# A change to a kernel

A Trainium2 kernel in raw Bass. Each change is traced through the code before it is run; then its result is given, and at the end why.

## The inputs

From the reference program:

~~~python
kernel_name = 'mk_xattn_ffn_d1_seqx_r8_1d4a5e'
~~~

The reference program's inputs, by name, type and shape:

~~~text
x: float32 [4, 256, 128]
ctx_768: float32 [4, 512, 96]
L0_xattn_Wq: float32 [128, 1024]
L0_xattn_Wk: float32 [96, 1024]
L0_xattn_Wv: float32 [96, 1024]
L0_xattn_Wo: float32 [1024, 128]
L0_xattn_bo: float32 [128]
L0_ffn_router_w: float32 [8, 128]
L0_ffn_router_b: float32 [8]
L0_ffn_w1: float32 [8, 128, 512]
L0_ffn_b1: float32 [8, 512]
L0_ffn_w2: float32 [8, 512, 128]
L0_ffn_b2: float32 [8, 128]
L0_ffn_gamma: float32 [128]
L0_ffn_beta: float32 [128]
~~~

## The kernel

This version passes the check below. Parts that the changes do not touch are left out, as marked.

~~~python
from contextlib import ExitStack
import concourse.bass as bass
from concourse import mybir
ALU = mybir.AluOpType
ACT = mybir.ActivationFunctionType
F32 = mybir.dt.float32
# ... lines 7 to 18 stand in the diff
    PAIRS = H // 2
    UNITS = B * PAIRS
# ... lines 21 to 28 stand in the diff
    with ExitStack() as ctx:
        def sb(name, shape, dt=F32):
            return ctx.enter_context(nc.sbuf_tensor(name, shape, dt))
        def bank(name):
            return ctx.enter_context(nc.psum_tensor(name, [P, 512], F32))
# ... lines 34 to 41 stand in the diff
        w1_sb = sb("w1_sb", [D, F])
        w2_sb = sb("w2_sb", [P, FC, D])
        b1_sb = sb("b1_sb", [P, FC])
        rows = sb("rows", [P, 4, D])
# ... lines 46 to 54 stand in the diff
        xn = sb("xn", [P, NT, D])
        values = sb("values", [P, KT, INNER])
        probs = sb("probs", [P, 4, NK])
        probsT = sb("probsT", [P, 2, 2, KT, NQ])
        negmax = sb("negmax", [P, 2, 4])
# ... lines 60 to 66 stand in the diff
        ve2, rs2 = sb("ve2", [P, TT]), sb("rs2", [P, TT])
        st3, mv3 = sb("st3", [P, TT, 6]), sb("mv3", [P, TT, 2])
        ve3, rs3 = sb("ve3", [P, TT]), sb("rs3", [P, TT])
        carrier2, carrier3 = sb("carrier2", [P, 1]), sb("carrier3", [P, 1])
        credits = sb("credits", [P, 4])
# ... lines 72 to 80 left out
        out_sb = sb("out_sb", [P, NT, D])
        score_bank = [bank(f"score_bank{i}") for i in range(4)]
        ptr_bank = bank("ptr_bank")
# ... lines 84 to 101 stand in the diff
        ptr_kept = sem("ptr_kept")
        pv_done, attn_kept, wo_done = sem("pv_done"), sem("attn_kept"), sem("wo_done")
        ln2_stats, ln2_aggr, ln2_eps, ln2_rstd = (sem(s) for s in ("ln2_stats", "ln2_aggr", "ln2_eps", "ln2_rstd"))
        t_made, tb2_made = sem("t_made"), sem("tb2_made")
        ffn_done = sem("ffn_done")
        ffn_kept = sem("ffn_kept")
        y_made, ln3_stats, ln3_aggr, ln3_eps, ln3_rstd = (sem(s) for s in ("y_made", "ln3_stats", "ln3_aggr", "ln3_eps", "ln3_rstd"))
        wo_kept = sem("wo_kept")
        x2b_made, yg_made = sem("x2b_made"), sem("yg_made")
        out_made, stored = sem("out_made"), sem("stored")
        tail_hid = sem("tail_hid")
        tail_relu = [sem("tail_relu_act"), sem("tail_relu_dve")]
        def cols(b, n):
            return slice(b * n, b * n + n) if isinstance(b, int) else bass.ds(b * n, n)
        def after(b):
            return nc.s_assert_within(b + 1, 1, B - 1,
                                      skip_runtime_bounds_check_because="used only where b < B - 1")
        def before(b):
            return (b * (B - 1)) // B
        def when(eng, holds, cond, emit):
            if holds:
                emit()
            else:
                with eng.If(cond()):
                    emit()
# ... lines 127 to 157 stand in the diff
            sp.wait_ge(stored, 16 * (B - 1 + TT))
        @block.gpsimd
        def _(pool):
            nc.gpsimd.memset(ident[:, :], 0.0).then_inc(consts_made, 1)
            nc.gpsimd.memset(neghalf[:, :], -0.5).then_inc(consts_made, 1)
            nc.gpsimd.memset(eps[:, :], EPS).then_inc(consts_made, 1)
# ... lines 164 to 184 stand in the diff
                return row.unsqueeze(1).to_broadcast([P, TT, D])
            with pool.Fori(0, B) as b:
                pool.wait_ge(ln2_aggr, b * TT + TT)
                nc.gpsimd.tensor_tensor(ve2[:, :], mv2[:, :, 1], eps[:, 0:TT], ALU.add).then_inc(ln2_eps, 1)
                pool.wait_ge(ln2_eps, b + 1)
                nc.gpsimd.tensor_tensor(rs2[:, :], ve2[:, :], neghalf[:, 0:TT], ALU.pow).then_inc(ln2_rstd, 1)
                nc.gpsimd.tensor_tensor(x2b[:, :, :], x2[:, :, :], per_tile(beta_b), ALU.add).then_inc(x2b_made, 1)
                pool.wait_ge(t_made, b * TT + TT)
                nc.gpsimd.tensor_tensor(tb2[:, :, :], t_sb[:, :, :], per_tile(b2_b), ALU.add).then_inc(tb2_made, 1)
                pool.wait_ge(ln3_aggr, b * TT + TT)
                nc.gpsimd.tensor_tensor(ve3[:, :], mv3[:, :, 1], eps[:, 0:TT], ALU.add).then_inc(ln3_eps, 1)
                pool.wait_ge(ln3_eps, b + 1)
# ... lines 197 to 218 stand in the diff
                nc.scalar.activation(probs[:, i, :], score_bank[i][:, :], ACT.Exp, bias=negmax[:, par, i:i + 1],
                                     accum_out=den[:, par, i:i + 1]).then_inc(exped, 1)
            def keep_transposed(n, par, i):
                h, qt = i // QT, i % QT
# ... lines 223 to 226 left out
            def keep_tT(fb):
                act.wait_ge(ffn_done, fb * 4 + 1)
                nc.scalar.activation(tT[:, :], pv_bank[:, 0:NQ], ACT.Copy).then_inc(ffn_kept, 1)
            def keep_hidden(fb, k):
                act.wait_ge(ffn_done, fb * 4 + 2 + k)
                for j in range(2):
                    c = 2 * k + j
# ... lines 234 to 260 stand in the diff
                    par, nxt = p % 2, (p + 1) % 2
                    n = b * (4 * PAIRS) + 4 * p
# ... lines 263 to 277 stand in the diff
                nc.scalar.activation(hid[:, c, :], score_bank[c][:, 0:NQ], ACT.Relu,
                                     bias=b1_sb[:, c:c + 1]).then_inc(tail_relu[0], 1)
        @block.vector
        def _(dve):
            def stats(st, mv, src, tiles, s_stats, s_aggr, base, carrier=None):
                for k, t in enumerate(tiles):
                    nc.vector.bn_stats(st[:, t, :], src[:, t, :]).then_inc(s_stats, 1)
                for k, t in enumerate(tiles):
                    if isinstance(base, int):
                        dve.wait_ge(s_stats, base + k + 1)
                    elif k == 0:
                        dve.wait_ge(s_stats, base + len(tiles))
                        nc.vector.memset(carrier[:, :], 0.0)
                    nc.vector.bn_aggr(mv[:, t, :], st[:, t, :]).then_inc(s_aggr, 1)
            def apply_norm(dst, src, mv, rs, t, s_made):
                nc.vector.tensor_scalar(dst[:, t, :], src[:, t, :], mv[:, t, 0:1], rs[:, t:t + 1],
# ... lines 294 to 313 stand in the diff
                                        negate=True).then_inc(maxed, 1)
            def row_rden(n, par, i):
                dve.wait_ge(exped, n + 1)
                nc.vector.reciprocal(rden[:, par, i:i + 1], den[:, par, i:i + 1]).then_inc(rden_made, 1)
            def row_norm(n, par, i):
                dve.wait_ge(rden_made, n + 1)
                nc.vector.tensor_scalar(probs[:, i, :], probs[:, i, :], rden[:, par, i:i + 1], None,
                                        ALU.mult).then_inc(normed, 1)
# ... lines 322 to 324 left out
            def residual(fb):
# ... lines 326 to 329 left out
                nc.vector.tensor_tensor(x2[:, :, :], wo_bank[:, 0:NQ].rearrange("p (t d) -> p t d", t=TT), xr,
                                        ALU.add).then_inc(wo_kept, 1)
                dve.wait_ge(wo_kept, fb + 2)
                stats(st2, mv2, x2, range(TT), ln2_stats, ln2_aggr, fb * TT, carrier2)
            def norm2(fb):
# ... lines 335 to 345 stand in the diff
                dve.wait_ge(ln3_rstd, fb + 1)
                for t in range(TT):
                    nc.vector.scalar_tensor_tensor(out=yg[:, t, :], in0=y_sb[:, t, :], scalar=mv3[:, t, 0:1],
                                                   in1=gamma_b, op0=ALU.subtract, op1=ALU.mult).then_inc(yg_made, 1)
                dve.wait_ge(x2b_made, fb + 1)
                for t in range(TT):
                    dve.wait_ge(yg_made, fb * TT + t + 1)
                    o = out_sb[:, fb * TT + t, :] if isinstance(fb, int) else \
                        out_sb[:, bass.ds(fb * TT + t, 1), :].rearrange("p t d -> p (t d)")
                    nc.vector.scalar_tensor_tensor(out=o, in0=yg[:, t, :], scalar=rs3[:, t:t + 1],
                                                   in1=x2b[:, t, :], op0=ALU.mult, op1=ALU.add).then_inc(out_made, 1)
# ... lines 357 to 397 stand in the diff
                        def scores_part():
                            if i:
# ... lines 400 to 404 left out
                        if i == 0:
                            row_norm(n + 3, par, 3)
                            if p == 1:
                                when(dve, False, lambda: b > 0, lambda: residual(before(b)))
# ... lines 409 to 419 stand in the diff
            residual(B - 1)
            norm2(B - 1)
            for c in range(1, FC, 2):
# ... lines 423 to 429 stand in the diff
            def three(dst, w, m, start=True):
                (w_hi, w_lo), (m_hi, m_lo) = w, m
# ... lines 432 to 462 stand in the diff
                                              ident[:, :])
                ins.then_inc(transposed, 1)
            def times_values(p, par, key_tiles):
                for kt in key_tiles:
                    for h in range(2):
                        c = (2 * p + h) * DH
                        ins = nc.tensor.matmul(pv_bank[h * DH:h * DH + DH, 0:NQ], values[:, kt, c:c + DH],
# ... lines 470 to 472 left out
            def out_project(p, par):
                for t in range(TT):
                    ins = nc.tensor.matmul(wo_bank[:, t * D:t * D + D], attnT[:, par, t * P:t * P + P],
# ... lines 476 to 478 left out
            def ffn_piece(k, fb):
                if k == 0:
                    pe.wait_ge(t_made, fb * TT + TT)
                    for t in range(TT):
                        ins = nc.tensor.transpose(pv_bank[:, t * P:t * P + P], t_sb[:, t, :], ident[:, :])
                elif k < 3:
                    pe.wait_ge(ffn_kept, fb * 4 + 4 + k)
                    for j in range(2):
                        c = 2 * (k - 1) + j
                        ins = nc.tensor.matmul(pv_bank[:, j * NQ:j * NQ + NQ], w1_sb[:, c * P:c * P + P], tT[:, :],
                                               start=True, stop=True)
                else:
                    pe.wait_ge(ffn_kept, fb * 4 + 4 + 3)
                    for t in range(TT):
                        for c in range(FC):
# ... lines 494 to 526 stand in the diff
                for p in range(PAIRS):
                    par, nxt = p % 2, (p + 1) % 2
                    u = b * PAIRS + p
                    n = b * (4 * PAIRS) + 4 * p
                    for i in range(4):
# ... lines 532 to 546 stand in the diff
                                if p >= 4:
                                    pe.wait_ge(ffn_kept, b * 4 + p - 3)
# ... lines 549 to 580 stand in the diff
            out_project(PAIRS - 1, 1)
            ffn_piece(0, B - 1)
            pe.wait_ge(ffn_kept, B * 4 + 1)
# ... lines 584 to 586 left out
            for c in range(FC):
                pe.wait_ge(tail_relu[c % 2], c // 2 + 1)
                for t in range(TT):
                    ins = nc.tensor.matmul(pv_bank[:, t * D:t * D + D], hid[:, c, t * P:t * P + P], w2_sb[:, c, :],
                                           start=(c == 0 and t == 0), stop=(c == FC - 1), skip_group_check=True)
            ins.then_inc(ffn_done, 1)
def kernel(x, ctx_768, L0_xattn_Wq, L0_xattn_Wk, L0_xattn_Wv, L0_xattn_Wo, L0_xattn_bo,
           L0_ffn_router_w, L0_ffn_router_b, L0_ffn_w1, L0_ffn_b1, L0_ffn_w2, L0_ffn_b2,
           L0_ffn_gamma, L0_ffn_beta):
    import numpy as np
    import concourse.bacc as bacc
# ... lines 598 to 610 stand in the diff
        "w1": np.asarray(L0_ffn_w1)[0],
        "b1T": np.asarray(L0_ffn_b1)[0].reshape(-1, P).T,
# ... lines 613 to 625 left out
~~~

## The check

Each version is built for the chip and then run in the instruction-level simulator with its race detector on. The run must end, and the outputs must be finite and agree with the reference within bounds. A version can fail by a data race, a semaphore race, a deadlock, NaN or inf, wrong values, a read of memory that it has not written, or a refusal by the build. The simulator fills memory that was never written with NaN and refuses most reads of bytes that still belong to an earlier tile. The race detector takes semaphore waits and drains, with what follows from them, as order. Queue order serves between TensorE's matmuls and transposes, except in the row-tile case below; on another engine it does not order a compute instruction's write after an earlier compute instruction's read, whatever the distance. It also counts as data races, when nothing orders them, two engines on one PSUM bank and 32-partition quadrant, reads included; two matmuls from different row tiles of one tiling mode into one bank and quadrant; and two Pool instructions in which different Q7 cores both read or both write the same 16 partitions, the cores being counted from each operand's start partition. A wait on an engine's compute instruction covers its earlier compute instructions. Most reads of SBUF or PSUM bytes last written under another tensor's name are refused, padding included.

## Change 1, to the kernel above

~~~diff
--- before.py
+++ after.py
@@ -7,12 +7,13 @@
 F32R = mybir.dt.float32r
 AX_X = mybir.AxisListType.X
 EPS = 1e-5
-def xattn_ffn_kernel(nc, x, ctxT, WqT, WkT, Wv, Wo, bo, w1, b1T, w2, b2, gamma, beta, out):
+def xattn_ffn_kernel(nc, x, ctxT, Wq, Wk, Wv, Wo, bo, w1, b1T, w2, b2, gamma, beta, out):
     P = 128
     N, D = x.shape
     C, NKB = ctxT.shape
-    DH, H, _ = WqT.shape
-    INNER = H * DH
+    INNER = Wq.shape[1]
+    DH = 64
+    H = INNER // DH
     F = w1.shape[1]
     B = 4
     NQ, NK = N // B, NKB // B
@@ -21,8 +22,7 @@
     QT, KT, TT = NQ // P, NK // P, NQ // P
     NT = N // P
     FC = F // P
-    GH = 4
-    GT = 4
+    LN_GROUPS = ((0, 2), (2, 6), (6, 8))
     HALF = INNER // 2
     SCALE = DH ** -0.5
     assert D == P and NK == 512 and QT == 2 and KT == 4 and FC == 4 and PAIRS == 8 and C <= P
@@ -34,8 +34,8 @@
         def sem(name):
             return ctx.enter_context(nc.semaphore(name))
         x_sb = sb("x_sb", [P, NT, D])
-        wqT_sb = sb("wqT_sb", [DH, H, D])
-        wkT_sb = sb("wkT_sb", [DH, H, C])
+        wq_sb = sb("wq_sb", [D, INNER])
+        wk_sb = sb("wk_sb", [C, INNER])
         ctx_sb = sb("ctx_sb", [C, NKB])
         wv_sb = sb("wv_sb", [C, INNER])
         wo_sb = sb("wo_sb", [P, PAIRS, D])
@@ -46,9 +46,12 @@
         bo_b, b2_b, gamma_b, beta_b = (rows[:, k, :] for k in range(4))
         ctx_hi, ctx_lo = sb("ctx_hi", [C, NKB], F32R), sb("ctx_lo", [C, NKB], F32R)
         wv_hi, wv_lo = sb("wv_hi", [C, INNER], F32R), sb("wv_lo", [C, INNER], F32R)
-        a_hi, a_lo = sb("a_hi", [D, H, C], F32R), sb("a_lo", [D, H, C], F32R)
+        wq_hi, wq_lo = sb("wq_hi", [D, INNER], F32R), sb("wq_lo", [D, INNER], F32R)
+        wk_hi, wk_lo = sb("wk_hi", [C, INNER], F32R), sb("wk_lo", [C, INNER], F32R)
         xnT_hi, xnT_lo = sb("xnT_hi", [D, N], F32R), sb("xnT_lo", [D, N], F32R)
-        t_hi, t_lo = sb("t_hi", [C, 2, 2 * NQ], F32R), sb("t_lo", [C, 2, 2 * NQ], F32R)
+        q_hh = sb("q_hh", [P, 2, 2, NQ], F32R)
+        k_hl = sb("k_hl", [P, 2, 2, NK], F32R)
+        q_lo = sb("q_lo", [P, 2, NQ], F32R)
         cv_hi = [sb(f"cv_hi{h}", [C, NK], F32R) for h in range(2)]
         cv_lo = [sb(f"cv_lo{h}", [C, NK], F32R) for h in range(2)]
         ident = sb("ident", [P, P])
@@ -60,7 +63,7 @@
         den = sb("den", [P, 2, 4])
         rden = sb("rden", [P, 2, 4])
         attnT = sb("attnT", [P, 2, NQ])
-        neghalf, eps = sb("neghalf", [P, GT]), sb("eps", [P, GT])
+        neghalf, eps = sb("neghalf", [P, NT]), sb("eps", [P, NT])
         st1, mv1 = sb("st1", [P, NT, 6]), sb("mv1", [P, NT, 2])
         ve1, rs1 = sb("ve1", [P, NT]), sb("rs1", [P, NT])
         st2, mv2 = sb("st2", [P, TT, 6]), sb("mv2", [P, TT, 2])
@@ -84,18 +87,22 @@
         pv_bank = bank("pv_bank")
         proj_bank = bank("proj_bank")
         wo_bank = bank("wo_bank")
-        ld_x, ld_wqk, ld_ctx, ld_wv = sem("ld_x"), sem("ld_wqk"), sem("ld_ctx"), sem("ld_wv")
+        ld_x0, ld_x1, ld_wq, ld_wk, ld_wv = sem("ld_x0"), sem("ld_x1"), sem("ld_wq"), sem("ld_wk"), sem("ld_wv")
+        ld_ctx0, ld_ctx1 = sem("ld_ctx0"), sem("ld_ctx1")
         ld_wo, ld_ffn, ld_rows = sem("ld_wo"), sem("ld_ffn"), sem("ld_rows")
         ld_cv = [sem("ld_cv0"), sem("ld_cv1")]
         consts_made = sem("consts_made")
         ctx_hi_made, ctx_lo_made = sem("ctx_hi_made"), sem("ctx_lo_made")
         ctx_rest = sem("ctx_rest")
+        wk_hi_made, wk_lo_made = sem("wk_hi_made"), sem("wk_lo_made")
+        wq_hi_made, wq_lo_made = sem("wq_hi_made"), sem("wq_lo_made")
         wv_hi_made, wv_lo_made = sem("wv_hi_made"), sem("wv_lo_made")
-        a_done, a_hi_made, a_lo_made = sem("a_done"), sem("a_hi_made"), sem("a_lo_made")
+        w_rest = sem("w_rest")
         ln1_stats, ln1_aggr, ln1_eps, ln1_rstd = sem("ln1_stats"), sem("ln1_aggr"), sem("ln1_eps"), sem("ln1_rstd")
         xn_made, xT_done, xT_hi_made, xT_lo_made = sem("xn_made"), sem("xT_done"), sem("xT_hi_made"), sem("xT_lo_made")
         xbo_made = sem("xbo_made")
-        proj_done, t_hi_made, t_lo_made = sem("proj_done"), sem("t_hi_made"), sem("t_lo_made")
+        q_done, q_hi_made, q_lo_made, q_doubled = sem("q_done"), sem("q_hi_made"), sem("q_lo_made"), sem("q_doubled")
+        k_done, k_hi_made, k_lo_made = sem("k_done"), sem("k_hi_made"), sem("k_lo_made")
         v_done, v_kept = sem("v_done"), sem("v_kept")
         scored, maxed, exped = sem("scored"), sem("maxed"), sem("exped")
         rden_made, normed, transposed = sem("rden_made"), sem("normed"), sem("transposed")
@@ -127,31 +134,51 @@
         block = ctx.enter_context(nc.Block())
         @block.sync
         def _(sp):
-            sp.dma_start(x_sb[:, :, :], x.rearrange("(t p) d -> p t d", p=P)).then_inc(ld_x, 16)
+            xt = x.rearrange("(t p) d -> p t d", p=P)
+            sp.dma_start(x_sb[:, 0:TT, :], xt[:, 0:TT, :]).then_inc(ld_x0, 16)
+            sp.dma_start(wk_sb[:, :], Wk).then_inc(ld_wk, 16)
             sp.dma_start(wv_sb[:, :], Wv).then_inc(ld_wv, 16)
+            sp.dma_start(x_sb[:, TT:NT, :], xt[:, TT:NT, :]).then_inc(ld_x1, 16)
+            def double_queries(u, par):
+                sp.wait_ge(q_hi_made, u + 1)
+                for h in range(2):
+                    src, dst = slice(h * DH, h * DH + DH), slice(DH - h * DH, P - h * DH)
+                    sp.dma_start(q_hh[dst, par, h, :].bitcast(F32), q_hh[src, par, h, :].bitcast(F32)).then_inc(q_doubled, 16)
+            def move_context(half, bb):
+                for dst, src in ((cv_hi[half], ctx_hi), (cv_lo[half], ctx_lo)):
+                    sp.dma_start(dst[:, :].bitcast(F32), src[:, cols(bb, NK)].bitcast(F32)).then_inc(ld_cv[half], 16)
+            double_queries(0, 0)
+            double_queries(1, 1)
             for k, row in enumerate((bo, b2, gamma, beta)):
                 sp.dma_start(rows[:, k, :], row.partition_broadcast(P)).then_inc(ld_rows, 16)
-            sp.dma_start(wo_sb[:, :, :], Wo.rearrange("(q p) d -> p q d", p=P)).then_inc(ld_wo, 16)
+            sp.wait_ge(ctx_hi_made, 1)
+            sp.wait_ge(ctx_lo_made, 1)
+            move_context(1, 0)
             sp.dma_start(w1_sb[:, :], w1).then_inc(ld_ffn, 16)
             sp.dma_start(w2_sb[:, :, :], w2.rearrange("(c p) d -> p c d", p=P)).then_inc(ld_ffn, 16)
             sp.dma_start(b1_sb[:, :], b1T).then_inc(ld_ffn, 16)
-            def move_context(half, bb):
-                for dst, src in ((cv_hi[half], ctx_hi), (cv_lo[half], ctx_lo)):
-                    sp.dma_start(dst[:, :].bitcast(F32), src[:, cols(bb, NK)].bitcast(F32)).then_inc(ld_cv[half], 16)
-            sp.wait_ge(ctx_hi_made, 1)
-            sp.wait_ge(ctx_lo_made, 1)
-            move_context(1, 0)
+            def store(fb):
+                sp.dma_start(out[cols(fb, NQ), :].rearrange("(t p) d -> p t d", p=P),
+                             out_sb[:, cols(fb, TT), :]).then_inc(stored, 16)
             with sp.Fori(0, B) as b:
-                with sp.If(b < B - 1):
-                    sp.wait_ge(ctx_rest, b * 2 + 2)
-                    sp.wait_ge(v_done, b * 8 + 4)
-                    move_context(0, after(b))
-                    sp.wait_ge(v_done, b * 8 + 8)
-                    move_context(1, after(b))
-                with sp.If(b > 0):
-                    sp.wait_ge(out_made, b * TT + 1)
-                    sp.dma_start(out[cols(before(b), NQ), :].rearrange("(t p) d -> p t d", p=P),
-                                 out_sb[:, cols(before(b), TT), :]).then_inc(stored, 16)
+                for p in range(PAIRS):
+                    when(sp, p < PAIRS - 2, lambda: b < B - 1,
+                         lambda: double_queries(b * PAIRS + p + 2, p % 2))
+                    if p == 2:
+                        with sp.If(b < B - 1):
+                            sp.wait_ge(ctx_rest, b * 2 + 2)
+                            sp.wait_ge(v_done, b * 8 + 4)
+                            move_context(0, after(b))
+                    if p == 4:
+                        with sp.If(b < B - 1):
+                            sp.wait_ge(v_done, b * 8 + 8)
+                            move_context(1, after(b))
+                    if p == 1:
+                        with sp.If(b > 1):
+                            sp.wait_ge(out_made, before(b) * TT + 1)
+                            store(before(before(b)))
+            sp.wait_ge(out_made, (B - 1) * TT + 1)
+            store(B - 2)
             for t in range((B - 1) * TT, NT):
                 sp.wait_ge(out_made, t + 2)
                 sp.dma_start(out[t * P:t * P + P, :], out_sb[:, t, :]).then_inc(stored, 16)
@@ -164,21 +191,33 @@
             pool.wait_ge(consts_made, 3)
             nc.gpsimd.affine_select(out=ident[:, :], in_=ident[:, :], compare_op=ALU.not_equal, fill=1.0,
                                     base=0, pattern=[[-1, P]], channel_multiplier=1).then_inc(consts_made, 1)
-            for g in range(NT // GT):
-                tiles = slice(g * GT, g * GT + GT)
-                pool.wait_ge(ln1_aggr, g * GT + GT)
-                nc.gpsimd.tensor_tensor(ve1[:, tiles], mv1[:, tiles, 1], eps[:, :], ALU.add).then_inc(ln1_eps, 1)
+            def rstd1(g):
+                tiles = slice(*LN_GROUPS[g])
+                pool.wait_ge(ln1_aggr, tiles.stop)
+                nc.gpsimd.tensor_tensor(ve1[:, tiles], mv1[:, tiles, 1], eps[:, tiles], ALU.add).then_inc(ln1_eps, 1)
                 pool.wait_ge(ln1_eps, g + 1)
-                nc.gpsimd.tensor_tensor(rs1[:, tiles], ve1[:, tiles], neghalf[:, :], ALU.pow).then_inc(ln1_rstd, 1)
-            pool.wait_ge(ld_ctx, 16)
+                nc.gpsimd.tensor_tensor(rs1[:, tiles], ve1[:, tiles], neghalf[:, tiles], ALU.pow).then_inc(ln1_rstd, 1)
+            def split(hi, lo, full, s_made, base):
+                nc.gpsimd.tensor_copy(hi, full).then_inc(s_made, 1)
+                pool.wait_ge(s_made, base + 1)
+                nc.gpsimd.tensor_tensor(lo, full, hi.bitcast(F32), ALU.subtract).then_inc(s_made, 1)
+            rstd1(0)
+            upper = slice(HALF, INNER)
+            pool.wait_ge(ld_wv, 16)
+            split(wv_hi[:, upper], wv_lo[:, upper], wv_sb[:, upper], w_rest, 0)
+            rstd1(1)
+            rstd1(2)
+            pool.wait_ge(ld_wk, 16)
+            split(wk_hi[:, upper], wk_lo[:, upper], wk_sb[:, upper], w_rest, 2)
+            pool.wait_ge(ld_wq, 16)
+            split(wq_hi[:, upper], wq_lo[:, upper], wq_sb[:, upper], w_rest, 4)
+            pool.wait_ge(ld_ctx1, 16)
             for b in range(1, B):
                 c = cols(b, NK)
-                nc.gpsimd.tensor_copy(ctx_hi[:, c], ctx_sb[:, c]).then_inc(ctx_rest, 1)
-                pool.wait_ge(ctx_rest, 2 * b - 1)
-                nc.gpsimd.tensor_tensor(ctx_lo[:, c], ctx_sb[:, c], ctx_hi[:, c].bitcast(F32),
-                                        ALU.subtract).then_inc(ctx_rest, 1)
+                split(ctx_hi[:, c], ctx_lo[:, c], ctx_sb[:, c], ctx_rest, 2 * b - 2)
             pool.wait_ge(ld_rows, 4 * 16)
-            pool.wait_ge(ld_x, 16)
+            pool.wait_ge(ld_x0, 16)
+            pool.wait_ge(ld_x1, 16)
             nc.gpsimd.tensor_tensor(xbo[:, :, :], x_sb[:, :, :],
                                     bo_b.unsqueeze(1).to_broadcast([P, NT, D]), ALU.add).then_inc(xbo_made, 1)
             def per_tile(row):
@@ -197,22 +236,29 @@
                 nc.gpsimd.tensor_tensor(rs3[:, :], ve3[:, :], neghalf[:, 0:TT], ALU.pow).then_inc(ln3_rstd, 1)
         @block.scalar
         def _(act):
-            act.dma_start(wqT_sb[:, :, :], WqT).then_inc(ld_wqk, 16)
-            act.dma_start(wkT_sb[:, :, :], WkT).then_inc(ld_wqk, 16)
-            act.dma_start(ctx_sb[:, :], ctxT).then_inc(ld_ctx, 16)
-            def keep_a_hi(g):
-                act.wait_ge(a_done, g + 1)
-                nc.scalar.activation(a_hi[:, GH * g:GH * g + GH, :].rearrange("d h c -> d (h c)"),
-                                     score_bank[g][:, 0:GH * C], ACT.Copy, scale=SCALE).then_inc(a_hi_made, 1)
+            act.dma_start(ctx_sb[:, 0:NK], ctxT[:, 0:NK]).then_inc(ld_ctx0, 16)
+            act.dma_start(wq_sb[:, :], Wq).then_inc(ld_wq, 16)
+            act.dma_start(ctx_sb[:, NK:NKB], ctxT[:, NK:NKB]).then_inc(ld_ctx1, 16)
+            act.dma_start(wo_sb[:, :, :], Wo.rearrange("(q p) d -> p q d", p=P)).then_inc(ld_wo, 16)
             def keep_xT_hi(g, src):
+                lo, hi = LN_GROUPS[g]
                 act.wait_ge(xT_done, g + 1)
-                nc.scalar.activation(xnT_hi[:, 512 * g:512 * g + 512], src[:, :], ACT.Copy).then_inc(xT_hi_made, 1)
-            def keep_t_hi(u, par):
-                act.wait_ge(proj_done, u + 1)
-                nc.scalar.activation(t_hi[:, par, :], proj_bank[0:C, :], ACT.Copy).then_inc(t_hi_made, 1)
-            def keep_values(n, half, kt):
+                nc.scalar.activation(xnT_hi[:, lo * P:hi * P], src[:, 0:(hi - lo) * P], ACT.Copy).then_inc(xT_hi_made, 1)
+            def keep_q_hi(u, par, src=proj_bank):
+                act.wait_ge(q_done, u + 1)
+                for h in range(2):
+                    r = slice(h * DH, h * DH + DH)
+                    ins = nc.scalar.activation(q_hh[r, par, h, :], src[r, 0:NQ], ACT.Copy, scale=SCALE)
+                ins.then_inc(q_hi_made, 1)
+            def keep_k_hi(u, par, src=proj_bank):
+                act.wait_ge(k_done, u + 1)
+                for h in range(2):
+                    r = slice(h * DH, h * DH + DH)
+                    ins = nc.scalar.activation(k_hl[r, par, h, :], src[r, :], ACT.Copy)
+                ins.then_inc(k_hi_made, 1)
+            def keep_values(n, half, kt, src=proj_bank):
                 act.wait_ge(v_done, n + 1)
-                nc.scalar.activation(values[:, kt, half * HALF:half * HALF + HALF], proj_bank[:, :],
+                nc.scalar.activation(values[:, kt, half * HALF:half * HALF + HALF], src[:, :],
                                      ACT.Copy).then_inc(v_kept, 1)
             def exp_tile(n, par, i):
                 act.wait_ge(maxed, n + 1)
@@ -234,27 +280,28 @@
                     ins = nc.scalar.activation(hid[:, c, :], pv_bank[:, j * NQ:j * NQ + NQ], ACT.Relu,
                                                bias=b1_sb[:, c:c + 1])
                 ins.then_inc(ffn_kept, 1)
-            act.wait_ge(ld_ctx, 16)
-            nc.scalar.activation(ctx_hi[:, 0:NK], ctx_sb[:, 0:NK], ACT.Copy).then_inc(ctx_hi_made, 1)
-            act.wait_ge(ld_wv, 16)
-            for half in range(2):
-                c = slice(half * HALF, half * HALF + HALF)
-                nc.scalar.activation(wv_hi[:, c], wv_sb[:, c], ACT.Copy).then_inc(wv_hi_made, 1)
-            keep_a_hi(0)
+            def high_half(hi, full, s_loaded, s_made):
+                act.wait_ge(s_loaded, 16)
+                nc.scalar.activation(hi, full, ACT.Copy).then_inc(s_made, 1)
+            high_half(ctx_hi[:, 0:NK], ctx_sb[:, 0:NK], ld_ctx0, ctx_hi_made)
+            high_half(wk_hi[:, 0:HALF], wk_sb[:, 0:HALF], ld_wk, wk_hi_made)
+            high_half(wq_hi[:, 0:HALF], wq_sb[:, 0:HALF], ld_wq, wq_hi_made)
+            high_half(wv_hi[:, 0:HALF], wv_sb[:, 0:HALF], ld_wv, wv_hi_made)
+            keep_k_hi(0, 0, score_bank[0])
             keep_xT_hi(0, ptr_bank)
-            for g in range(1, H // GH):
-                keep_a_hi(g)
-            keep_t_hi(0, 0)
+            keep_q_hi(0, 0, proj_bank)
+            keep_k_hi(1, 1, score_bank[1])
+            keep_q_hi(1, 1, wo_bank)
+            exp_tile(0, 0, 0)
+            keep_values(0, 0, 0, score_bank[2])
+            keep_values(1, 0, 1, score_bank[3])
+            exp_tile(1, 0, 1)
             keep_xT_hi(1, pv_bank)
-            keep_values(0, 0, 0)
-            keep_t_hi(1, 1)
-            keep_values(1, 0, 1)
-            exp_tile(0, 0, 0)
-            exp_tile(1, 0, 1)
-            keep_values(2, 0, 2)
             exp_tile(2, 0, 2)
+            keep_values(2, 0, 2, ptr_bank)
             exp_tile(3, 0, 3)
-            keep_values(3, 0, 3)
+            keep_xT_hi(2, wo_bank)
+            keep_values(3, 0, 3, proj_bank)
             act.wait_ge(ld_ffn, 3 * 16)
             with act.Fori(0, B) as b:
                 for p in range(PAIRS):
@@ -263,15 +310,18 @@
                     for i in range(4):
                         keep_transposed(n + i, par, i)
                         when(act, p < PAIRS - 1, lambda: b < B - 1, lambda: exp_tile(n + 4 + i, nxt, i))
+                        if i == 0:
+                            when(act, p < PAIRS - 2, lambda: b < B - 1,
+                                 lambda: keep_q_hi(b * PAIRS + p + 2, par))
                         if i == 1:
                             when(act, p < PAIRS - 2, lambda: b < B - 1,
-                                 lambda: keep_t_hi(b * PAIRS + p + 2, par))
+                                 lambda: keep_k_hi(b * PAIRS + p + 2, par))
+                    when(act, p < 4, lambda: b < B - 1,
+                         lambda: keep_values(b * 8 + 4 + p, 1 if p < 4 else 0, p % 4))
                     if p == 3:
                         when(act, False, lambda: b > 0, lambda: keep_tT(before(b)))
                     if p in (4, 5):
                         when(act, False, lambda: b > 0, lambda: keep_hidden(before(b), p - 4))
-                    when(act, p < 4, lambda: b < B - 1,
-                         lambda: keep_values(b * 8 + 4 + p, 1 if p < 4 else 0, p % 4))
             keep_tT(B - 1)
             for c in range(0, FC, 2):
                 act.wait_ge(tail_hid, c + 1)
@@ -294,20 +344,25 @@
                                         ALU.subtract, ALU.mult).then_inc(s_made, 1)
             def low_half(lo, full, hi, s_made):
                 nc.vector.tensor_tensor(lo, full, hi.bitcast(F32), ALU.subtract).then_inc(s_made, 1)
-            def keep_a_lo(g):
-                heads = slice(GH * g, GH * g + GH)
-                dve.wait_ge(a_hi_made, g + 1)
-                nc.vector.scalar_tensor_tensor(out=a_lo[:, heads, :].rearrange("d h c -> d (h c)"),
-                                               in0=score_bank[g][:, 0:GH * C], scalar=SCALE,
-                                               in1=a_hi[:, heads, :].rearrange("d h c -> d (h c)").bitcast(F32),
-                                               op0=ALU.mult, op1=ALU.subtract).then_inc(a_lo_made, 1)
             def keep_xT_lo(g, src):
-                c = slice(512 * g, 512 * g + 512)
+                lo, hi = LN_GROUPS[g]
                 dve.wait_ge(xT_hi_made, g + 1)
-                low_half(xnT_lo[:, c], src[:, :], xnT_hi[:, c], xT_lo_made)
-            def keep_t_lo(u, par):
-                dve.wait_ge(t_hi_made, u + 1)
-                low_half(t_lo[:, par, :], proj_bank[0:C, :], t_hi[:, par, :], t_lo_made)
+                low_half(xnT_lo[:, lo * P:hi * P], src[:, 0:(hi - lo) * P], xnT_hi[:, lo * P:hi * P], xT_lo_made)
+            def keep_q_lo(u, par, src=proj_bank):
+                dve.wait_ge(q_hi_made, u + 1)
+                for h in range(2):
+                    r = slice(h * DH, h * DH + DH)
+                    ins = nc.vector.scalar_tensor_tensor(out=q_lo[r, par, :], in0=src[r, 0:NQ], scalar=SCALE,
+                                                         in1=q_hh[r, par, h, :].bitcast(F32),
+                                                         op0=ALU.mult, op1=ALU.subtract)
+                ins.then_inc(q_lo_made, 1)
+            def keep_k_lo(u, par, src=proj_bank):
+                dve.wait_ge(k_hi_made, u + 1)
+                for h in range(2):
+                    r, across = slice(h * DH, h * DH + DH), slice(DH - h * DH, P - h * DH)
+                    ins = nc.vector.tensor_tensor(k_hl[across, par, h, :], src[r, :],
+                                                  k_hl[r, par, h, :].bitcast(F32), ALU.subtract)
+                ins.then_inc(k_lo_made, 1)
             def row_max(n, par, i):
                 dve.wait_ge(scored, n + 1)
                 nc.vector.tensor_reduce(negmax[:, par, i:i + 1], score_bank[i][:, :], AX_X, ALU.max,
@@ -335,11 +390,12 @@
                 dve.wait_ge(ln2_rstd, fb + 1)
                 for t in range(TT):
                     apply_norm(t_sb, x2, mv2, rs2, t, t_made)
-            def finish_y(fb, done, kept):
+            def finish_y(fb, done):
                 dve.wait_ge(ffn_done, done)
                 dve.wait_ge(tb2_made, fb + 1)
                 nc.vector.tensor_tensor(y_sb[:, :, :], pv_bank[:, 0:NQ].rearrange("p (t d) -> p t d", t=TT),
                                         tb2[:, :, :], ALU.add).then_inc(ffn_kept, 1)
+            def y_stats(fb, kept):
                 dve.wait_ge(ffn_kept, kept)
                 stats(st3, mv3, y_sb, range(TT), ln3_stats, ln3_aggr, fb * TT, carrier3)
             def last_sum(fb):
@@ -357,41 +413,54 @@
             nc.vector.memset(credits[:, 0:1], 0.0).then_inc(ffn_kept, 4)
             nc.vector.memset(credits[:, 1:2], 0.0).then_inc(wo_kept, 1)
             nc.vector.memset(credits[:, 2:3], 0.0).then_inc(out_made, 1)
-            dve.wait_ge(ld_x, 16)
-            stats(st1, mv1, x_sb, range(0, GT), ln1_stats, ln1_aggr, 0)
-            stats(st1, mv1, x_sb, range(GT, NT), ln1_stats, ln1_aggr, GT)
+            nc.vector.memset(credits[:, 3:4], 0.0).then_inc(ptr_kept, 1)
+            def stats1(g):
+                stats(st1, mv1, x_sb, range(*LN_GROUPS[g]), ln1_stats, ln1_aggr, LN_GROUPS[g][0])
+            def norm1(g):
+                dve.wait_ge(ln1_rstd, g + 1)
+                for t in range(*LN_GROUPS[g]):
+                    apply_norm(xn, x_sb, mv1, rs1, t, xn_made)
+            dve.wait_ge(ld_x0, 16)
+            stats1(0)
             dve.wait_ge(ctx_hi_made, 1)
             low_half(ctx_lo[:, 0:NK], ctx_sb[:, 0:NK], ctx_hi[:, 0:NK], ctx_lo_made)
-            dve.wait_ge(ln1_rstd, 1)
-            for t in range(GT):
-                apply_norm(xn, x_sb, mv1, rs1, t, xn_made)
-            for half in range(2):
-                c = slice(half * HALF, half * HALF + HALF)
-                dve.wait_ge(wv_hi_made, half + 1)
-                low_half(wv_lo[:, c], wv_sb[:, c], wv_hi[:, c], wv_lo_made)
-            keep_a_lo(0)
+            dve.wait_ge(wk_hi_made, 1)
+            low_half(wk_lo[:, 0:HALF], wk_sb[:, 0:HALF], wk_hi[:, 0:HALF], wk_lo_made)
+            norm1(0)
+            dve.wait_ge(wq_hi_made, 1)
+            low_half(wq_lo[:, 0:HALF], wq_sb[:, 0:HALF], wq_hi[:, 0:HALF], wq_lo_made)
+            keep_k_lo(0, 0, score_bank[0])
             keep_xT_lo(0, ptr_bank)
-            dve.wait_ge(xT_lo_made, 1)
-            nc.vector.memset(credits[:, 3:4], 0.0).then_inc(ptr_kept, 1)
-            for g in range(1, H // GH):
-                keep_a_lo(g)
-            keep_t_lo(0, 0)
-            dve.wait_ge(ln1_rstd, 2)
-            for t in range(GT, NT):
-                apply_norm(xn, x_sb, mv1, rs1, t, xn_made)
+            dve.wait_ge(wv_hi_made, 1)
+            low_half(wv_lo[:, 0:HALF], wv_sb[:, 0:HALF], wv_hi[:, 0:HALF], wv_lo_made)
+            keep_q_lo(0, 0, proj_bank)
+            keep_k_lo(1, 1, score_bank[1])
+            dve.wait_ge(ld_x1, 16)
+            stats1(1)
+            keep_q_lo(1, 1, wo_bank)
+            row_max(0, 0, 0)
+            norm1(1)
+            row_rden(0, 0, 0)
+            row_max(1, 0, 1)
+            row_norm(0, 0, 0)
+            stats1(2)
+            row_rden(1, 0, 1)
+            row_max(2, 0, 2)
+            row_norm(1, 0, 1)
             keep_xT_lo(1, pv_bank)
-            keep_t_lo(1, 1)
-            for i in range(4):
-                row_max(i, 0, i)
-                if i:
-                    row_rden(i - 1, 0, i - 1)
-                    row_norm(i - 1, 0, i - 1)
+            norm1(2)
+            row_rden(2, 0, 2)
+            row_max(3, 0, 3)
+            row_norm(2, 0, 2)
+            keep_xT_lo(2, wo_bank)
             with dve.Fori(0, B) as b:
                 for p in range(PAIRS):
                     par, nxt = p % 2, (p + 1) % 2
                     n = b * (4 * PAIRS) + 4 * p
                     for i in range(4):
                         if i == 0:
+                            if p == 7:
+                                when(dve, False, lambda: b > 0, lambda: finish_y(before(b), before(b) * 4 + 4))
                             row_rden(n + 3, par, 3)
                         if i == 3:
                             when(dve, p > 0, lambda: b > 0, lambda: keep_attn(b * PAIRS + p - 1, nxt))
@@ -409,11 +478,13 @@
                             if p == 2:
                                 when(dve, False, lambda: b > 0, lambda: norm2(before(b)))
                             if p == 7:
-                                when(dve, False, lambda: b > 0,
-                                     lambda: finish_y(before(b), before(b) * 4 + 4, before(b) * 4 + 8))
+                                when(dve, False, lambda: b > 0, lambda: y_stats(before(b), before(b) * 4 + 8))
+                        if i == 1:
+                            when(dve, p < PAIRS - 2, lambda: b < B - 1,
+                                 lambda: keep_q_lo(b * PAIRS + p + 2, par))
                         if i == 2:
                             when(dve, p < PAIRS - 2, lambda: b < B - 1,
-                                 lambda: keep_t_lo(b * PAIRS + p + 2, par))
+                                 lambda: keep_k_lo(b * PAIRS + p + 2, par))
                     if p == 7:
                         when(dve, False, lambda: b > 0, lambda: last_sum(before(b)))
             keep_attn(UNITS - 1, 1)
@@ -423,7 +494,8 @@
                 dve.wait_ge(tail_hid, c + 1)
                 nc.vector.tensor_scalar(hid[:, c, :], score_bank[c][:, 0:NQ], b1_sb[:, c:c + 1], 0.0,
                                         ALU.add, ALU.max).then_inc(tail_relu[1], 1)
-            finish_y(B - 1, (B - 1) * 4 + 2, B * 4 + 2)
+            finish_y(B - 1, (B - 1) * 4 + 2)
+            y_stats(B - 1, B * 4 + 2)
             last_sum(B - 1)
         @block.tensor
         def _(pe):
@@ -432,31 +504,29 @@
                 nc.tensor.matmul(dst, w_hi, m_hi, start=start, stop=False)
                 nc.tensor.matmul(dst, w_hi, m_lo, start=False, stop=False)
                 return nc.tensor.matmul(dst, w_lo, m_hi, start=False, stop=True)
-            def make_a(g):
-                for j in range(GH):
-                    h = GH * g + j
-                    ins = nc.tensor.matmul(score_bank[g][:, j * C:j * C + C], wqT_sb[:, h, :], wkT_sb[:, h, :],
-                                           start=True, stop=True)
-                ins.then_inc(a_done, 1)
             def transpose_x(g, dst):
-                pe.wait_ge(xn_made, GT * g + GT)
-                for j in range(GT):
-                    ins = nc.tensor.transpose(dst[:, j * P:j * P + P], xn[:, GT * g + j, :], ident[:, :])
+                lo, hi = LN_GROUPS[g]
+                pe.wait_ge(xn_made, hi)
+                for t in range(lo, hi):
+                    ins = nc.tensor.transpose(dst[:, (t - lo) * P:(t - lo) * P + P], xn[:, t, :], ident[:, :])
                 ins.then_inc(xT_done, 1)
-            def project(p, bb):
-                for h in range(2):
-                    hh = 2 * p + h
-                    ins = three(proj_bank[0:C, h * NQ:h * NQ + NQ], (a_hi[:, hh, :], a_lo[:, hh, :]),
-                                (xnT_hi[:, cols(bb, NQ)], xnT_lo[:, cols(bb, NQ)]))
-                ins.then_inc(proj_done, 1)
-            def value_piece(chi, clo, half, kt):
+            def project_q(p, bb, dst=proj_bank):
+                c = slice(p * P, p * P + P)
+                three(dst[:, 0:NQ], (wq_hi[:, c], wq_lo[:, c]),
+                      (xnT_hi[:, cols(bb, NQ)], xnT_lo[:, cols(bb, NQ)])).then_inc(q_done, 1)
+            def project_k(p, bb, dst=proj_bank):
+                c = slice(p * P, p * P + P)
+                three(dst[:, :], (wk_hi[:, c], wk_lo[:, c]),
+                      (ctx_hi[:, cols(bb, NK)], ctx_lo[:, cols(bb, NK)])).then_inc(k_done, 1)
+            def value_piece(chi, clo, half, kt, dst=proj_bank):
                 k, c = slice(kt * P, kt * P + P), slice(half * HALF, half * HALF + HALF)
-                three(proj_bank[:, :], (chi[:, k], clo[:, k]), (wv_hi[:, c], wv_lo[:, c])).then_inc(v_done, 1)
-            def score(par, i, bb):
+                three(dst[:, :], (chi[:, k], clo[:, k]), (wv_hi[:, c], wv_lo[:, c])).then_inc(v_done, 1)
+            def score(par, i):
                 h, qt = i // QT, i % QT
-                q = slice(h * NQ + qt * P, h * NQ + qt * P + P)
-                three(score_bank[i][:, :], (t_hi[:, par, q], t_lo[:, par, q]),
-                      (ctx_hi[:, cols(bb, NK)], ctx_lo[:, cols(bb, NK)])).then_inc(scored, 1)
+                q, r = slice(qt * P, qt * P + P), slice(h * DH, h * DH + DH)
+                nc.tensor.matmul(score_bank[i][:, :], q_hh[:, par, h, q], k_hl[:, par, h, :], start=True, stop=False)
+                nc.tensor.matmul(score_bank[i][:, :], q_lo[r, par, q], k_hl[r, par, h, :],
+                                 start=False, stop=True).then_inc(scored, 1)
             def transpose_probs(i):
                 for kt in range(KT):
                     ins = nc.tensor.transpose(ptr_bank[:, kt * P:kt * P + P], probs[:, i, kt * P:kt * P + P],
@@ -494,33 +564,35 @@
                             ins = nc.tensor.matmul(pv_bank[:, t * D:t * D + D], hid[:, c, t * P:t * P + P],
                                                    w2_sb[:, c, :], start=(c == 0), stop=(c == FC - 1))
                 ins.then_inc(ffn_done, 1)
-            pe.wait_ge(ld_wqk, 32)
-            for g in range(H // GH):
-                make_a(g)
+            pe.wait_ge(ctx_lo_made, 1)
+            pe.wait_ge(wk_lo_made, 1)
+            project_k(0, 0, score_bank[0])
+            project_k(1, 0, score_bank[1])
             pe.wait_ge(consts_made, 4)
             transpose_x(0, ptr_bank)
-            pe.wait_ge(a_lo_made, 1)
+            pe.wait_ge(wq_lo_made, 1)
             pe.wait_ge(xT_lo_made, 1)
-            project(0, 0)
+            project_q(0, 0, proj_bank)
+            project_q(1, 0, wo_bank)
+            pe.wait_ge(wv_lo_made, 1)
+            value_piece(ctx_hi, ctx_lo, 0, 0, score_bank[2])
+            value_piece(ctx_hi, ctx_lo, 0, 1, score_bank[3])
+            value_piece(ctx_hi, ctx_lo, 0, 2, ptr_bank)
+            pe.wait_ge(q_lo_made, 1)
+            pe.wait_ge(k_lo_made, 1)
+            pe.wait_ge(q_doubled, 32)
+            score(0, 0)
+            value_piece(ctx_hi, ctx_lo, 0, 3, proj_bank)
+            pe.wait_ge(k_lo_made, 2)
+            score(0, 1)
             transpose_x(1, pv_bank)
-            pe.wait_ge(ctx_lo_made, 1)
-            pe.wait_ge(wv_lo_made, 2)
-            pe.wait_ge(t_lo_made, 1)
-            value_piece(ctx_hi, ctx_lo, 0, 0)
             pe.wait_ge(v_kept, 1)
-            project(1, 0)
-            pe.wait_ge(t_lo_made, 2)
-            value_piece(ctx_hi, ctx_lo, 0, 1)
-            pe.wait_ge(a_lo_made, 4)
-            score(0, 0, 0)
-            score(0, 1, 0)
+            score(0, 2)
             pe.wait_ge(v_kept, 2)
-            value_piece(ctx_hi, ctx_lo, 0, 2)
-            score(0, 2, 0)
-            score(0, 3, 0)
-            pe.wait_ge(v_kept, 3)
-            value_piece(ctx_hi, ctx_lo, 0, 3)
-            pe.wait_ge(xT_lo_made, 2)
+            score(0, 3)
+            pe.wait_ge(q_lo_made, 2)
+            transpose_x(2, wo_bank)
+            pe.wait_ge(xT_lo_made, 3)
             pe.wait_ge(ld_wo, 16)
             pe.wait_ge(ld_ffn, 3 * 16)
             with pe.Fori(0, B) as b:
@@ -532,15 +604,27 @@
                         def next_score():
                             pe.wait_ge(exped, n + i + 1)
                             if i == 0:
-                                pe.wait_ge(t_lo_made, u + 2)
-                                if p == PAIRS - 1:
-                                    pe.wait_ge(ctx_rest, b * 2 + 2)
-                            score(nxt, i, after(b) if p == PAIRS - 1 else b)
+                                pe.wait_ge(q_lo_made, u + 2)
+                                pe.wait_ge(k_lo_made, u + 2)
+                                pe.wait_ge(q_doubled, u * 32 + 64)
+                            score(nxt, i)
                         when(pe, p < PAIRS - 1, lambda: b < B - 1, next_score)
                         pe.wait_ge(normed, n + i + 1)
+                        if i == 0 and p == 0:
+                            pe.wait_ge(v_kept, b * 8 + 4)
                         pe.wait_ge(ptr_kept, n + i + 1)
                         transpose_probs(i)
                         if i == 0:
+                            def next_queries():
+                                if p == 5:
+                                    with pe.If(b < B - 1):
+                                        pe.wait_ge(v_kept, b * 8 + 4 + p)
+                                else:
+                                    pe.wait_ge(v_kept, b * 8 + 4 + p)
+                                if p == 2:
+                                    pe.wait_ge(w_rest, 6)
+                                project_q((p + 2) % PAIRS, b if p < PAIRS - 2 else after(b))
+                            when(pe, p < PAIRS - 2, lambda: b < B - 1, next_queries)
                             def prev_values():
                                 if p in (1, 5):
                                     pe.wait_ge(v_kept, b * 8 + 4 + p - 1)
@@ -549,32 +633,32 @@
                                 times_values((p - 1) % PAIRS, nxt, range(0, KT // 2))
                             when(pe, p > 0, lambda: b > 0, prev_values)
                         if i == 1:
-                            def next_project():
-                                if p == 5:
-                                    with pe.If(b < B - 1):
-                                        pe.wait_ge(v_kept, b * 8 + 4 + p)
-                                else:
-                                    pe.wait_ge(v_kept, b * 8 + 4 + p)
-                                project((p + 2) % PAIRS, b if p < PAIRS - 2 else after(b))
-                            when(pe, p < PAIRS - 2, lambda: b < B - 1, next_project)
+                            def next_keys():
+                                pe.wait_ge(q_lo_made, u + 3)
+                                if p == 6:
+                                    pe.wait_ge(ctx_rest, b * 2 + 2)
+                                project_k((p + 2) % PAIRS, b if p < PAIRS - 2 else after(b))
+                            when(pe, p < PAIRS - 2, lambda: b < B - 1, next_keys)
                         if i == 2:
                             when(pe, p > 0, lambda: b > 0,
                                  lambda: times_values((p - 1) % PAIRS, nxt, range(KT // 2, KT)))
                         if i == 3:
+                            def next_value_piece():
+                                pe.wait_ge(k_lo_made, u + 3)
+                                if p == 0:
+                                    pe.wait_ge(w_rest, 2)
+                                half = 1 if p < 4 else 0
+                                pe.wait_ge(ld_cv[half], (b + 1) * 32)
+                                value_piece(cv_hi[half], cv_lo[half], half, p % 4)
+                            when(pe, p < 4, lambda: b < B - 1, next_value_piece)
                             def prev_project():
                                 pe.wait_ge(attn_kept, u)
+                                if 3 <= p <= 6:
+                                    when(pe, False, lambda: b > 0, lambda: ffn_piece(p - 3, before(b)))
                                 if p == 1:
                                     pe.wait_ge(wo_kept, b + 1)
                                 out_project((p - 1) % PAIRS, nxt)
                             when(pe, p > 0, lambda: b > 0, prev_project)
-                            if 3 <= p <= 6:
-                                when(pe, False, lambda: b > 0, lambda: ffn_piece(p - 3, before(b)))
-                            def next_value_piece():
-                                pe.wait_ge(t_lo_made, u + 3)
-                                half = 1 if p < 4 else 0
-                                pe.wait_ge(ld_cv[half], (b + 1) * 32)
-                                value_piece(cv_hi[half], cv_lo[half], half, p % 4)
-                            when(pe, p < 4, lambda: b < B - 1, next_value_piece)
             pe.wait_ge(ptr_kept, UNITS * 4 + 1)
             times_values(PAIRS - 1, 1, range(KT))
             pe.wait_ge(attn_kept, UNITS)
@@ -598,13 +682,12 @@
     from concourse.bass_utils import run_bass_kernel_spmd
     B, NQ, D = x.shape
     C = ctx_768.shape[2]
-    H, DH, P = 16, 64, 128
-    Wq, Wk = np.asarray(L0_xattn_Wq), np.asarray(L0_xattn_Wk)
+    P = 128
     arrays = {
         "x": np.asarray(x).reshape(B * NQ, D),
         "ctxT": np.asarray(ctx_768).transpose(2, 0, 1).reshape(C, -1),
-        "WqT": Wq.reshape(D, H, DH).transpose(2, 1, 0),
-        "WkT": Wk.reshape(C, H, DH).transpose(2, 1, 0),
+        "Wq": np.asarray(L0_xattn_Wq),
+        "Wk": np.asarray(L0_xattn_Wk),
         "Wv": np.asarray(L0_xattn_Wv),
         "Wo": np.asarray(L0_xattn_Wo),
         "bo": np.asarray(L0_xattn_bo),
~~~

### Trace

1. Hunks in order.
- Signature and head: `Wq`, `Wk` replace the transposed forms; `LN_GROUPS` is (0,2),(2,6),(6,8).
- SBUF: `wq_sb`, `wk_sb`, their hi/lo splits, `q_hh`, `k_hl`, `q_lo`; `a_*` and `t_*` removed; `eps`, `neghalf` widened to NT.
- Semaphores: split loads, `w_rest`, `q_*`, `k_*`, `q_doubled`.
- SP: halves of x, `double_queries`, and stores one batch later.
- Pool: `rstd1`, `split`.
- ACT: `keep_q_hi`, `keep_k_hi`, new prologue.
- DVE: `keep_q_lo`, `keep_k_lo`, `finish_y` split in two, new prologue.
- PE: `project_q`, `project_k`, two-matmul `score`, new prologue, reordered loop.
- Host: arrays `Wq`, `Wk`.

2. Arithmetic of `score`. For h=0, `q_hh[0:64]` is q_hi from ACT and `q_hh[64:128]` is its DMA copy. `k_hl[0:64]` is k_hi and `k_hl[64:128]` is k_lo, written by `k_hl[across, par, h, :]`. The full product is q_hi·k_hi + q_hi·k_lo; the second matmul adds q_lo·k_hi. h=1 mirrors this. SCALE enters both q_hi and q_lo once. Values agree with the old three-term form.

3. Operands. `keep_k_lo` has its PSUM input and its SBUF input both at `r`, so they start in one quadrant; the output starts at 64 or 0. By the Trainium skill's Vector page, an output quadrant change only holds the instruction. The DMAs stay within one leading partition dimension. Each matmul output is at most 512 fp32, one bank. Row tiles: bank i always has h = i//2, so its K=64 matmul always uses the same row tile; the K=128 one is another tiling mode. No pair of different row tiles of one mode meets in a bank.

4. Prologue banks.
- `score_bank[0]` is reused by `score(0, 0)` after `k_lo_made` 1; bank 1 after `k_lo_made` 2.
- Banks 2 and 3 are reused after `v_kept` 1 and 2.
- `ptr_bank`: value piece 2 comes after `xT_lo_made` 1; the first `transpose_probs` comes after `v_kept` 4.
- `proj_bank`: value piece 3 comes after `q_lo_made` 1.
- `wo_bank`: `transpose_x(2, wo_bank)` comes after `q_lo_made` 2, and later use after `xT_lo_made` 3.

These close.

5. Loop use of `proj_bank`. At b=0, p=0: project_q waits `v_kept` 4, project_k waits `q_lo_made` u+3=3, the value piece waits `k_lo_made` 3. At p=1: `v_kept` 5. At b=3, p=5, the `v_kept` wait is skipped; the last user was project_k at p=4, unit u+1, and `next_score` at i=0 waits `k_lo_made` u+2. Closed. At b=1, p=0 the wait is 12, and batch 0 gives 4+8=12 pieces.

6. Overwrite of `q_hh` and `k_hl`. Are the old readers finished? Unit u+2 is projected in pair u, after all scores of unit u were issued in pair u-1. ACT waits `q_done` or `k_done`, which covers earlier PE instructions. SP's copy follows `q_hi_made`. Closed.

7. Weights and values. At p=2 PE waits `w_rest` 6 before pair 4; at p=0 it waits `w_rest` 2 before half 1 of wv. Pool's increments are in order 2, 4, 6. Half 0 of `values` is overwritten from p=4, i=3, after pair 3's products at p=4, i=2. Closed.

8. Deadlock. SP at p=2 waits `v_done` b*8+4, reached before the iteration's own pieces. At p=4 it waits b*8+8, reached at p=3, i=3, and PE by then needs no later doubling than those issued. The store at b=2, p=1 waits `out_made` 3, which is the credit plus batch 0. DVE's `finish_y` at p=7, i=0 waits FFN piece 3, issued at p=6, i=3; PE's p=7 wait on `ffn_kept` b*4+4 equals the credit 4 plus 4(b-1) plus 4. No cycle appears. Some DVE lines in the loop are left out.

9. `q_doubled` in the loop. Each unit issues two DMAs of 16, so 32 per unit. In pair u PE waits `pe.wait_ge(q_doubled, u * 32 + 64)`, that is, units 0 to u+1 all complete. The copies of u+2 need `q_hi_made` u+3, hence `project_q(u+2)`, which PE issues after that wait. So at each loop wait no later copy can be in flight. Closed.

10. `q_doubled` in the prologue. SP runs `double_queries(0, 0)` then `double_queries(1, 1)`, whose only waits are `q_hi_made` 1 and 2. PE issues `project_q(0, 0, proj_bank)` and `project_q(1, 0, wo_bank)` together, before `pe.wait_ge(q_doubled, 32)`. ACT's `keep_q_hi(1, 1, wo_bank)` depends on neither that wait nor the first copies. Thus four DMAs worth 64 may be in flight while PE waits for 32.

Does the DMA queue order their completion? The DMA page says completion is not FIFO per issuing engine, and that two DMAs in flight on one semaphore can fill each other's count. A mix of partial engine counts can bring the count to 32 while a unit 0 copy is still landing. `score(0, 0)` then reads `q_hh[:, 0, 0, :]` whose upper half is not ordered after its DMA. The waits between, `wv_lo_made` 1, `q_lo_made` 1 and `k_lo_made` 1, come from DVE and say nothing of the copies.

11. Other shared DMA semaphores: `ld_rows` is waited at 64, its total, `ld_ffn` at 48, its total, and `stored` at `16 * (B - 1 + TT)`, its total. `ld_cv` is waited at 32 per round, with the next round after `v_done`. x and ctx have one semaphore per part. Only `q_doubled` at 32 is waited midway with later increments unordered.

12. Weighing. Arithmetic, banks, weights and loop order close. The fault is the prologue wait of step 10: different increments can meet it. It is a semaphore race first, with the unordered read of `q_hh` as its consequence. In a run where copies finish in issue order the values would be right, so only the detector would report it. The forecast is a semaphore race, with a pass remaining if same-queue copies are taken as ordered.

Verdict before the run: it fails with a semaphore race (chance of passing: 33 in 100).

### Result

The version failed with a semaphore race.

~~~text
SemaphoreRace: PE (I-1418) waits for semaphore $135 q_doubled >= 32, which can be met by SP (I-57) (incremented it to 16), SP (I-58) (incremented it to 32) and also by SP (I-60) (incremented it to 48), SP (I-61) (incremented it to 64): on hardware the wait may pass after either.
~~~

## Trying a fix

Step 10 found this fault: `q_doubled >= 32` on PE counts SP's I-57 and I-58 (16, 32), the unit 0 copies, while I-60 and I-61 (48, 64), the unit 1 copies, are ordered after neither. SP must hold unit 1 until unit 0 has landed; one wait there needs no second semaphore.

~~~diff
--- before.py
+++ after.py
@@ -149,4 +149,5 @@
                     sp.dma_start(dst[:, :].bitcast(F32), src[:, cols(bb, NK)].bitcast(F32)).then_inc(ld_cv[half], 16)
             double_queries(0, 0)
+            sp.wait_ge(q_doubled, 32)
             double_queries(1, 1)
             for k, row in enumerate((bo, b2, gamma, beta)):
~~~

The unit 1 increments now follow the 32 that PE counts, so they are safe for its wait. SP's own wait has only the unit 0 copies before it, and these need only `q_hi_made` 1, so no cycle forms. In the loop, `project_q` of unit u+2 follows the wait for u * 32 + 64. `ld_cv` rounds are separated by `v_done`. The remaining risk is a data race that the first fault hid, perhaps at a left-out line; a pass is likely. Chance of passing: 86 in 100.

The patched version passed the check.

The pass confirms that step 10's race was the one fault the check met; the patched version was not run on a chip. The patch cures it: unit 1's increments follow the counted ones. It gives up the overlap of the two units' prologue copies, and SP's later issues wait as well. Another place to mend is `q_doubled` itself, split by `par`, with PE's waits recounted. The tries' numbers hold.

## Why change 1 failed

An increment that a wait does not count is safe when it is ordered after the wait or after the increments counted; the copies of unit 1 had neither order. The Trainium skill's DMA page gives the ground: completion is not FIFO per issuing engine, and two DMAs in flight on one semaphore can fill each other's count. On a chip the same race could therefore give a stale read; this kernel was not run there.

Before the change no DMA stood here: ACT and DVE wrote `t_hi` and `t_lo`, and PE's wait on `t_lo_made` covered both.

The trace in hindsight. Step 10 decided it, and steps 9 and 11 rightly confined the fault to the prologue. Recounted: step 9's loop wait `u * 32 + 64` covers units 0 to u+1, and unit u+2 is projected only afterwards; step 8's `out_made` 3 is one credit plus two tiles; step 5's 12 is 4 plus 8. Step 1's "halves of x" is wrong: the two loads take tiles 0 to 1 and tiles 2 to 7. Nothing in the verdict rested on it.

The result settles step 12's doubt whether copies from one queue count as ordered: their completions do not. Step 8's deadlock check rested partly on left-out DVE lines, as it said. The patched version's run found no deadlock or bank fault there.

To carry over. When a change adds DMAs that share a semaphore, check at each wait below the final total whether later DMAs on it can be in flight before the counted ones have landed. If they can, hold them until the counted ones have landed, or give each in-flight buffer its own semaphore and recount every wait.
